# Pacing waits on the row gathers in the two light edge passes (sum and mlp)

A Trainium2 kernel in raw Bass, reviewed for correctness before it was run.

## The reference

~~~python
import numpy as np
import jax
import jax.numpy as jnp
def _softmax(x, axis=-1):
    return jax.nn.softmax(x, axis=axis)
def _gelu(x):
    return jax.nn.gelu(x, approximate=True)
def _silu(x):
    return jax.nn.silu(x)
def _sigmoid(x):
    return jax.nn.sigmoid(x)
def _layernorm(x, axis=-1, eps=1e-05):
    m = jnp.mean(x, axis=axis, keepdims=True)
    v = jnp.var(x, axis=axis, keepdims=True)
    return (x - m) / jnp.sqrt(v + eps)
def _scatter_add(tgt, idx, src, axis=0):
    return tgt.at[idx].add(src)
def _segment_sum(src, seg, n):
    return jax.ops.segment_sum(src, seg, n)
kernel_name = 'mk_gnn_resnorm_d4_gnn_r8_725115'
def setup_inputs(seed: int=0):
    np.random.seed(seed)
    _w = jnp.asarray
    def _rec_inputs():
        import jax
        import jax.numpy as jnp
        _gk = jax.random.key(seed)
        x = -0.0003713 + 1 * jax.random.normal(jax.random.fold_in(_gk, 1), (12500, 128), jnp.float32)
        src = jax.random.randint(jax.random.fold_in(_gk, 2), (200000,), 0, 12500, jnp.int32)
        dst = jax.random.randint(jax.random.fold_in(_gk, 3), (200000,), 0, 12500, jnp.int32)
        _o = jnp.argsort(dst, stable=True)
        src = src[_o]
        dst = dst[_o]
        edge_weight = jax.random.uniform(jax.random.fold_in(_gk, 13), (200000,), jnp.float32, 0.0, 0.999998)
        return (x, src, dst, edge_weight)
    x, src, dst, edge_weight = _rec_inputs()
    def _L0_gnn_setup():
        import jax, jax.numpy as jnp
        import numpy as np
        N_NODES = 12500
        N_INCID = 250000
        HIDDEN = 128
        N_HE = 12500
        key = jax.random.key(seed)
        k1, k2, k3 = jax.random.split(key, 3)
        node_feats = jax.random.normal(k1, (N_NODES, HIDDEN), dtype=jnp.float32)
        hyperedge_index = jax.random.randint(k2, (2, N_INCID), 0, N_HE, dtype=jnp.int64)
        bound = float(np.sqrt(6.0 / (HIDDEN + 1)))
        W = jax.random.uniform(k3, (1, HIDDEN), dtype=jnp.float32, minval=-bound, maxval=bound)
        return {'node_feats': node_feats, 'hyperedge_index': hyperedge_index, 'num_hyperedges': N_HE, 'W': W}
    _L0_gnn_all = _L0_gnn_setup()
    _L0_gnn_in = {k: v for k, v in _L0_gnn_all.items() if k in ('W',)}
    del _L0_gnn_all
    def _L1_gnn_setup():
        import jax, jax.numpy as jnp
        import numpy as np
        LEAKY_SLOPE = 0.2
        N_NODES = 6250
        N_EDGES = 100000
        IN_DIM = 128
        OUT_DIM = 64
        HEADS = 4
        MLP_HID = 256
        MLP_OUT = 128
        def _gat_forward(node_embeddings, src, dst, W_n, a_src, a_dst, mlp_W1, mlp_b1, mlp_W2, mlp_b2):
            N = node_embeddings.shape[0]
            h = jnp.einsum('nc,hcd->nhd', node_embeddings, W_n)
            s_src = jnp.einsum('nhd,hd->nh', h, a_src)
            s_dst = jnp.einsum('nhd,hd->nh', h, a_dst)
            e = jax.nn.leaky_relu(s_src[src] + s_dst[dst], negative_slope=LEAKY_SLOPE)
            e_max = jax.ops.segment_max(e, dst, num_segments=N)
            ex = jnp.exp(e - e_max[dst])
            den = jax.ops.segment_sum(ex, dst, num_segments=N)
            m = h[src]
            num = jax.ops.segment_sum(ex[:, :, None] * m, dst, num_segments=N)
            safe_den = jnp.where(den > 0, den, 1.0)
            head_out = jax.nn.relu(num / safe_den[:, :, None])
            concat = head_out.reshape(N, -1)
            hidden = jax.nn.relu(concat @ mlp_W1 + mlp_b1)
            return hidden @ mlp_W2 + mlp_b2
        key = jax.random.key(seed)
        ks = jax.random.split(key, 10)
        node_embeddings = jax.random.normal(ks[0], (N_NODES, IN_DIM), dtype=jnp.float32)
        src = jax.random.randint(ks[1], (N_EDGES,), 0, N_NODES, dtype=jnp.int32)
        dst = jax.random.randint(ks[2], (N_EDGES,), 0, N_NODES, dtype=jnp.int32)
        W_n = jax.random.normal(ks[3], (HEADS, IN_DIM, OUT_DIM), dtype=jnp.float32) * (1.0 / np.sqrt(IN_DIM))
        a_src = jax.random.normal(ks[4], (HEADS, OUT_DIM), dtype=jnp.float32) * (1.0 / np.sqrt(OUT_DIM))
        a_dst = jax.random.normal(ks[5], (HEADS, OUT_DIM), dtype=jnp.float32) * (1.0 / np.sqrt(OUT_DIM))
        mlp_W1 = jax.random.normal(ks[6], (HEADS * OUT_DIM, MLP_HID), dtype=jnp.float32) * (1.0 / np.sqrt(HEADS * OUT_DIM))
        mlp_b1 = jnp.zeros((MLP_HID,), dtype=jnp.float32)
        mlp_W2 = jax.random.normal(ks[7], (MLP_HID, MLP_OUT), dtype=jnp.float32) * (1.0 / np.sqrt(MLP_HID))
        mlp_b2 = jnp.zeros((MLP_OUT,), dtype=jnp.float32)
        return {'node_embeddings': node_embeddings, 'src': src, 'dst': dst, 'W_n': W_n, 'a_src': a_src, 'a_dst': a_dst, 'mlp_W1': mlp_W1, 'mlp_b1': mlp_b1, 'mlp_W2': mlp_W2, 'mlp_b2': mlp_b2}
    _L1_gnn_all = _L1_gnn_setup()
    _L1_gnn_in = {k: v for k, v in _L1_gnn_all.items() if k in ('W_n', 'a_src', 'a_dst', 'mlp_W1', 'mlp_b1', 'mlp_W2', 'mlp_b2')}
    del _L1_gnn_all
    def _L2_gnn_setup():
        import jax, jax.numpy as jnp
        import numpy as np
        N_NODES = 6250
        N_EDGES = 100000
        IN_FEAT = 128
        OUT_FEAT = 128
        key = jax.random.key(seed)
        k1, k2, k3 = jax.random.split(key, 3)
        x = jax.random.normal(k1, (N_NODES, IN_FEAT), dtype=jnp.float32)
        edge_index = jax.random.randint(k2, (2, N_EDGES), 0, N_NODES, dtype=jnp.int32)
        limit = np.sqrt(6.0 / (IN_FEAT + OUT_FEAT)).astype(np.float32)
        W = jax.random.uniform(k3, (IN_FEAT, OUT_FEAT), minval=-limit, maxval=limit, dtype=jnp.float32)
        b = jnp.zeros((OUT_FEAT,), dtype=jnp.float32)
        return {'x': x, 'edge_index': edge_index, 'W': W, 'b': b}
    _L2_gnn_all = _L2_gnn_setup()
    _L2_gnn_in = {k: v for k, v in _L2_gnn_all.items() if k in ('W', 'b')}
    del _L2_gnn_all
    def _L3_gnn_setup():
        import jax, jax.numpy as jnp
        import numpy as np
        HID = 128
        N_NODES = 6250
        N_EDGES = 75000
        def _layernorm(x, gamma, beta, eps=1e-05):
            mu = jnp.mean(x, axis=-1, keepdims=True)
            var = jnp.var(x, axis=-1, keepdims=True)
            return (x - mu) * jax.lax.rsqrt(var + eps) * gamma + beta
        key = jax.random.key(seed)
        ks = jax.random.split(key, 12)
        d = HID
        s = lambda fan_in: 1.0 / np.sqrt(fan_in)
        return {'hidden': jax.random.normal(ks[0], (N_NODES, d), dtype=jnp.float32), 'edge_index': jax.random.randint(ks[1], (2, N_EDGES), 0, N_NODES, dtype=jnp.int32), 'edge_weight': jax.random.uniform(ks[2], (N_EDGES,), dtype=jnp.float32), 'We1': jax.random.uniform(ks[3], (2 * d + 1, d), jnp.float32, -s(2 * d + 1), s(2 * d + 1)), 'be1': jnp.zeros((d,), jnp.float32), 'We2': jax.random.uniform(ks[4], (d, d), jnp.float32, -s(d), s(d)), 'be2': jnp.zeros((d,), jnp.float32), 'Wu1': jax.random.uniform(ks[5], (2 * d, d), jnp.float32, -s(2 * d), s(2 * d)), 'bu1': jnp.zeros((d,), jnp.float32), 'Wu2': jax.random.uniform(ks[6], (d, d), jnp.float32, -s(d), s(d)), 'bu2': jnp.zeros((d,), jnp.float32), 'gamma': jnp.ones((d,), jnp.float32), 'beta': jnp.zeros((d,), jnp.float32)}
    _L3_gnn_all = _L3_gnn_setup()
    _L3_gnn_in = {k: v for k, v in _L3_gnn_all.items() if k in ('We1', 'be1', 'We2', 'be2', 'Wu1', 'bu1', 'Wu2', 'bu2', 'gamma', 'beta')}
    del _L3_gnn_all
    return {'x': x, 'src': src, 'dst': dst, 'edge_weight': edge_weight, 'L0_gnn_W': _L0_gnn_in['W'], 'L1_gnn_W_n': _L1_gnn_in['W_n'], 'L1_gnn_a_src': _L1_gnn_in['a_src'], 'L1_gnn_a_dst': _L1_gnn_in['a_dst'], 'L1_gnn_mlp_W1': _L1_gnn_in['mlp_W1'], 'L1_gnn_mlp_b1': _L1_gnn_in['mlp_b1'], 'L1_gnn_mlp_W2': _L1_gnn_in['mlp_W2'], 'L1_gnn_mlp_b2': _L1_gnn_in['mlp_b2'], 'L2_gnn_W': _L2_gnn_in['W'], 'L2_gnn_b': _L2_gnn_in['b'], 'L3_gnn_We1': _L3_gnn_in['We1'], 'L3_gnn_be1': _L3_gnn_in['be1'], 'L3_gnn_We2': _L3_gnn_in['We2'], 'L3_gnn_be2': _L3_gnn_in['be2'], 'L3_gnn_Wu1': _L3_gnn_in['Wu1'], 'L3_gnn_bu1': _L3_gnn_in['bu1'], 'L3_gnn_Wu2': _L3_gnn_in['Wu2'], 'L3_gnn_bu2': _L3_gnn_in['bu2'], 'L3_gnn_gamma': _L3_gnn_in['gamma'], 'L3_gnn_beta': _L3_gnn_in['beta']}
def reference(x, src, dst, edge_weight, L0_gnn_W, L1_gnn_W_n, L1_gnn_a_src, L1_gnn_a_dst, L1_gnn_mlp_W1, L1_gnn_mlp_b1, L1_gnn_mlp_W2, L1_gnn_mlp_b2, L2_gnn_W, L2_gnn_b, L3_gnn_We1, L3_gnn_be1, L3_gnn_We2, L3_gnn_be2, L3_gnn_Wu1, L3_gnn_bu1, L3_gnn_Wu2, L3_gnn_bu2, L3_gnn_gamma, L3_gnn_beta):
    import jax
    import jax.numpy as jnp
    def _L0_gnn_ref(node_feats, hyperedge_index, num_hyperedges, W):
        import jax, jax.numpy as jnp
        import numpy as np
        N_NODES = 12500
        N_INCID = 250000
        HIDDEN = 128
        N_HE = 12500
        node_idx = hyperedge_index[0]
        he_idx = hyperedge_index[1]
        gathered = node_feats[node_idx]
        scores = jnp.einsum('ed,d->e', gathered, W[0])
        seg_max = jax.ops.segment_max(scores, he_idx, num_segments=num_hyperedges)
        seg_max = jnp.where(jnp.isfinite(seg_max), seg_max, 0.0)
        w = jnp.exp(scores - seg_max[he_idx])
        denom = jax.ops.segment_sum(w, he_idx, num_segments=num_hyperedges)
        w_norm = w / jnp.maximum(denom, 1e-20)[he_idx]
        out = jax.ops.segment_sum(w_norm[:, None] * gathered, he_idx, num_segments=num_hyperedges)
        return out
    def _L1_gnn_ref(node_embeddings, src, dst, W_n, a_src, a_dst, mlp_W1, mlp_b1, mlp_W2, mlp_b2):
        import jax, jax.numpy as jnp
        import numpy as np
        LEAKY_SLOPE = 0.2
        N_NODES = 6250
        N_EDGES = 100000
        IN_DIM = 128
        OUT_DIM = 64
        HEADS = 4
        MLP_HID = 256
        MLP_OUT = 128
        def _gat_forward(node_embeddings, src, dst, W_n, a_src, a_dst, mlp_W1, mlp_b1, mlp_W2, mlp_b2):
            N = node_embeddings.shape[0]
            h = jnp.einsum('nc,hcd->nhd', node_embeddings, W_n)
            s_src = jnp.einsum('nhd,hd->nh', h, a_src)
            s_dst = jnp.einsum('nhd,hd->nh', h, a_dst)
            e = jax.nn.leaky_relu(s_src[src] + s_dst[dst], negative_slope=LEAKY_SLOPE)
            e_max = jax.ops.segment_max(e, dst, num_segments=N)
            ex = jnp.exp(e - e_max[dst])
            den = jax.ops.segment_sum(ex, dst, num_segments=N)
            m = h[src]
            num = jax.ops.segment_sum(ex[:, :, None] * m, dst, num_segments=N)
            safe_den = jnp.where(den > 0, den, 1.0)
            head_out = jax.nn.relu(num / safe_den[:, :, None])
            concat = head_out.reshape(N, -1)
            hidden = jax.nn.relu(concat @ mlp_W1 + mlp_b1)
            return hidden @ mlp_W2 + mlp_b2
        return _gat_forward(node_embeddings, src, dst, W_n, a_src, a_dst, mlp_W1, mlp_b1, mlp_W2, mlp_b2)
    def _L2_gnn_ref(x, edge_index, W, b):
        import jax, jax.numpy as jnp
        import numpy as np
        N_NODES = 6250
        N_EDGES = 100000
        IN_FEAT = 128
        OUT_FEAT = 128
        n = x.shape[0]
        loops = jnp.arange(n, dtype=edge_index.dtype)
        src = jnp.concatenate([edge_index[0], loops])
        dst = jnpp_concat = jnp.concatenate([edge_index[1], loops])
        deg = jax.ops.segment_sum(jnp.ones_like(dst, dtype=x.dtype), dst, num_segments=n)
        dinv = jnp.where(deg > 0, jax.lax.rsqrt(deg), 0.0)
        norm = dinv[src] * dinv[dst]
        h = x @ W
        msgs = h[src] * norm[:, None]
        out = jax.ops.segment_sum(msgs, dst, num_segments=n) + b
        return jax.nn.gelu(out, approximate=False)
    def _L3_gnn_ref(hidden, edge_index, edge_weight, We1, be1, We2, be2, Wu1, bu1, Wu2, bu2, gamma, beta):
        import jax, jax.numpy as jnp
        import numpy as np
        HID = 128
        N_NODES = 6250
        N_EDGES = 75000
        def _layernorm(x, gamma, beta, eps=1e-05):
            mu = jnp.mean(x, axis=-1, keepdims=True)
            var = jnp.var(x, axis=-1, keepdims=True)
            return (x - mu) * jax.lax.rsqrt(var + eps) * gamma + beta
        src, dst = (edge_index[0], edge_index[1])
        edge_inputs = jnp.concatenate([hidden[src], hidden[dst], edge_weight[:, None]], axis=1)
        h = jax.nn.gelu(edge_inputs @ We1 + be1, approximate=False)
        messages = h @ We2 + be2
        aggregated = jax.ops.segment_sum(messages, dst, num_segments=hidden.shape[0])
        u = jnp.concatenate([hidden, aggregated], axis=1)
        u = jax.nn.gelu(u @ Wu1 + bu1, approximate=False)
        updated = u @ Wu2 + bu2
        return _layernorm(hidden + updated, gamma, beta)
    edge_index = jnp.stack([src, dst])
    x = _layernorm(x + _L0_gnn_ref(x, edge_index, 12500, L0_gnn_W), axis=-1)
    x = _layernorm(x + _L1_gnn_ref(x, src, dst, L1_gnn_W_n, L1_gnn_a_src, L1_gnn_a_dst, L1_gnn_mlp_W1, L1_gnn_mlp_b1, L1_gnn_mlp_W2, L1_gnn_mlp_b2), axis=-1)
    x = _layernorm(x + _L2_gnn_ref(x, edge_index, L2_gnn_W, L2_gnn_b), axis=-1)
    x = _layernorm(x + _L3_gnn_ref(x, edge_index, edge_weight, L3_gnn_We1, L3_gnn_be1, L3_gnn_We2, L3_gnn_be2, L3_gnn_Wu1, L3_gnn_bu1, L3_gnn_Wu2, L3_gnn_bu2, L3_gnn_gamma, L3_gnn_beta), axis=-1)
    return x
_drawn_inputs = setup_inputs
def setup_inputs(seed=0):
    import zlib
    import numpy as np
    out = dict(_drawn_inputs(seed))
    spreads = {'L1_gnn_mlp_b1': (0.0, 0.1),
     'L1_gnn_mlp_b2': (0.0, 0.1),
     'L2_gnn_b': (0.0, 0.1),
     'L3_gnn_be1': (0.0, 0.1),
     'L3_gnn_be2': (0.0, 0.1),
     'L3_gnn_bu1': (0.0, 0.413),
     'L3_gnn_bu2': (0.0, 0.1),
     'L3_gnn_gamma': (1.0, 0.2),
     'L3_gnn_beta': (0.0, 0.1)}
    factors = {'edge_weight': 53.035}
    for name, (base, spread) in spreads.items():
        noise = np.random.default_rng([zlib.crc32(name.encode()), seed]).standard_normal(out[name].shape)
        drawn = base * np.exp(spread * noise) if base else spread * noise
        out[name] = jnp.asarray(drawn.astype(out[name].dtype))
    for name, factor in factors.items():
        out[name] = (out[name] * factor).astype(out[name].dtype)
    return out
~~~

## The kernel before

This version passed the check below.

Parts that the change does not touch are left out, as marked.

~~~python
from contextlib import ExitStack
import concourse.bass as bass
from concourse import mybir
F32 = mybir.dt.float32
BF16 = mybir.dt.bfloat16
I32 = mybir.dt.int32
U8 = mybir.dt.uint8
ALU = mybir.AluOpType
ACT = mybir.ActivationFunctionType
AX = mybir.AxisListType
P = 128
N = 12500
F = 128
E = 200000
H = 4
DH = 64
NT = -(-N // P)
NP = NT * P
NLAST = N - (NT - 1) * P
NB = 16
EB = NB * P
B = -(-E // EB)
ELAST = E - (B - 1) * EB
PAD_NODE = NP - 1
RANKS = N + 4 * P + 4
TILES = -(-E // P)
GR = -(-TILES // 4)
SIZE = [min(4, TILES - 4 * g) for g in range(GR)]
QB, BASE, REL = 64, 32, 0
DRANKS = NP + 2 * P
BIG = 1.0e30
SEED = 1597463007.0
RING = 8
APART = 6
FETCHED = ([], [NB * b + NB - 1 for b in range(6, 96, APART)])
DEEP = 3
FETCHED0 = [NB * b + NB - 1 for b in range(9, 90, APART)]
W0, W1, XR = F + 1, H * DH + H + 1, F + 8
GX = 18
assert B <= P and ELAST % P == 64
def one_hot(eng, out, iota, index, weight=None):
    if weight is None:
        return eng.tensor_scalar(out, iota, index, None, ALU.is_equal)
    return eng.tensor_scalar(out, iota, index, weight, ALU.is_equal, ALU.mult)
def prog(nc, a, out, stop=99, debug=False):
    kind = "ExternalOutput" if debug else "Internal"
    def dram(name, shape, dt):
        return nc.dram_tensor(name, shape, dt, kind=kind).ap()
    wcol_d = dram("wcol_d", (P, B * NB), F32)
    pen_d = dram("pen_d", (B * NB, P + 1), F32)
    rowpen_d = dram("rowpen_d", (2, B, NB), F32)
    lrrow_d = dram("lrrow_d", (B, EB), U8)
    base_d = dram("base_d", (B, NB), I32)
    rel_d = dram("rel_d", (B, NB), I32)
    qbase_d = dram("qbase_d", (B, NB // 4), I32)
    t0_d = dram("t0_d", (NP, W0), F32)
    t1_d = dram("t1_d", (NP, W1), F32)
    t2_d = dram("t2_d", (NP, F), F32)
    t3_d = dram("t3_d", (NP, F), F32)
    xp_d = dram("xp_d", (DRANKS, XR), F32)
    bd_d = dram("bd_d", (DRANKS, F), F32)
    deg_d = dram("deg_d", (NT, 3, P), BF16)
    far_d = dram("far_d", (sum(map(len, FETCHED)), P), I32)
    lrn_d = dram("lrn_d", (NT, P), BF16)
    with ExitStack() as top:
        def sb(name, shape, dt=F32, ctx=top):
            return ctx.enter_context(nc.sbuf_tensor(name, shape, dt))
        iota = sb("iota", [P, P])
        iotap = sb("iotap", [P, 1])
        ident = sb("ident", [P, P])
        ones = sb("ones", [P, P])
        eps = sb("eps", [P, 1])
# ... lines 73 to 76 left out
        s_far = [top.enter_context(nc.semaphore(f"s_far{i}")) for i in range(DEEP)]
# ... lines 78 to 80 left out
        wb = sb("wb", [P, F], F32, first)
        num = dict(grank=sb("grank", [P, NT], I32, first), gnode=sb("gnode", [P, NT], I32, first), degn=sb("degn", [P, NT], F32, first),
                   rb=sb("rb", [1, NT], I32, first))
        hi = sb("hi", [P, B, NB], F32, first)
        lo = sb("lo", [P, B, NB], F32, first)
        s_g = [top.enter_context(nc.semaphore(f"s_ring{i}")) for i in range(RING)]
        s_in = [top.enter_context(nc.semaphore(f"s_in{i}")) for i in range(3)]
        consts = dict(s_g=s_g, landed=[0] * RING, s_in=s_in, come=[0] * 3, s_far=s_far, far=[0] * DEEP, iota=iota, iotap=iotap, ident=ident, ones=ones, eps=eps,
                      idx=idx, lr=lr, regs=regs, lrf=lrf, hi=hi, lo=lo, wb=wb, num=num)
        d = dict(pen=pen_d, rowpen=rowpen_d, lrrow=lrrow_d, wcol=wcol_d, x=t0_d[:, 0:F],
                 deg=deg_d, lrn=lrn_d, far=far_d, t1=t1_d, t2=t2_d, t3=t3_d, xp=xp_d, bd=bd_d)
        with ExitStack() as ctx:
            acc = sb("acc0", [P, 1, RANKS], F32, ctx)
            with nc.psum_tensor("hist", [NT, P], F32) as hist:
                with ExitStack() as ring:
                    rows = sb("rows0", [P, 32, 4, W0], F32, ring)
                    tables = dict(wcol=wcol_d, pen=pen_d, rowpen=rowpen_d, lrrow=lrrow_d, base=base_d, rel=rel_d, qbase=qbase_d,
                                  t0=t0_d, bd=bd_d, xp=xp_d)
                    prepare(nc, sb, acc, rows, wn, vs, consts, a, tables)
                    if stop <= 0:
                        return
                    for i, n in enumerate((16, 16, 16, 16, 8)):
                        consts["landed"][i] += 16 * n
                    edge_soft(nc, sb, 1, t0_d, acc, hist, dict(consts, rows=rows, src=a["src"]), d)
                    for i, n in enumerate((32, 32, 20, 20, 19)):
                        consts["landed"][i + 3] += 16 * n
# ... lines 107 to 116 left out
        big = sb("big", [P, 2, RANKS])
        edge_soft(nc, sb, H, t1_d, big, None, dict(consts, dn=dn, dinv=dinv, gout=gout), d)
        if debug:
            dump(nc, big[:, :, :].rearrange("p a r -> p (a r)"), dram("acc1_d", (P, 2 * RANKS), F32))
# ... lines 121 to 127 left out
        consts["flist"] = sb("flist", [33, max(map(len, FETCHED)) * P], I32)
        edge_light(nc, sb, "sum", t2_d, big, dict(consts, dn=dn, w=w, a=a), d)
        node2(nc, sb, big, dinv, w, consts, a, d)
        if stop <= 5:
            return
        edge_light(nc, sb, "mlp", t3_d, big, dict(consts, bet=w["bet"], crow=a["L3_gnn_We1"][2 * F:2 * F + 1, :]), dict(d, dst=bd_d))
        node3(nc, sb, big, gout, w, consts, a, d, out)
def prepare(nc, sb, acc, rows, wn, vs, c, a, d):
# ... lines 136 to 138 left out
    CT, NC = 14, 7
    assert NT == CT * NC and 4 * GX + 4 * CT <= 4 * 32
    flat = rows[:, :, :, :].rearrange("p g t f -> p (g t) f")
    with ExitStack() as ctx:
        def s(name, shape, dt=F32):
            return sb(name, shape, dt, ctx)
        def sem(name):
            return ctx.enter_context(nc.semaphore(name))
# ... lines 147 to 165 left out
        ti = [ctx.enter_context(nc.psum_tensor(f"ti{i}", [P, 4, P], F32)) for i in range(2)]
        tp = [ctx.enter_context(nc.psum_tensor(f"tp{i}", [P, 4, P], F32)) for i in range(2)]
        offp = ctx.enter_context(nc.psum_tensor("offp", [P, 1], F32))
        pv = ctx.enter_context(nc.psum_tensor("pv", [P, 2 * H], F32))
        side = ctx.enter_context(nc.psum_tensor("side", [P, 512], F32))
# ... lines 171 to 174 left out
        PAD, CONST, SRCF, HL, CUM, REST, BASES = range(1, 8)
# ... lines 176 to 392 left out
def dump(nc, src, dst):
    with nc.semaphore("s_dump" + dst.tensor.name) as s, nc.Block() as block:
# ... lines 395 to 402 left out
def edge_light(nc, sb, mode, table, acc, c, d):
    mlp = mode == "mlp"
    NR, NS, ND, NW = RING, 4, 4, 2
    PE, DVE, SP = mybir.EngineType.PE, mybir.EngineType.DVE, mybir.EngineType.SP
    NQ = NB // 4
    with ExitStack() as ctx:
        def s(name, shape, dt=F32):
            return sb(f"{name}_{mode}", shape, dt, ctx)
        def ps(name, shape):
            return ctx.enter_context(nc.psum_tensor(f"{name}_{mode}", shape, F32))
        def sem(name):
            return ctx.enter_context(nc.semaphore(f"{name}_{mode}"))
        rows = s("rows", [P, NR, 4, F])
        idx, lr, regs = c["idx"], c["lr"], c["regs"]
        lanes = ([], FETCHED[1] if mlp else [])
        lane = {t: (q, k) for q, tiles in enumerate(lanes) for k, t in enumerate(tiles)}
        S = s("S", [P, NS, 4, P])
# ... lines 420 to 422 left out
        if mlp:
# ... lines 424 to 427 left out
            ST = s("ST", [P, 2, 4, P])
            pre = [ps(f"pre{i}", [P, 4, P]) for i in range(2)]
            s_base = sem("s_base")
            s_edge = [sem(f"s_edge{i}") for i in range(NW)]
            s_dw = [sem(f"s_dw{i}") for i in range(ND)]
            s_st, s_ex, s_pre, s_gelu = sem("s_st"), sem("s_ex"), sem("s_pre"), sem("s_gelu")
        else:
            we2, we2T = s("we2", [P, F]), s("we2T", [P, F])
            be2, be9, betc, buc = s("be2", [P, 1]), s("be9", [P, 9]), s("betc", [P, 1]), s("buc", [P, 1])
            bu2, be3 = s("bu2", [3, F]), s("be3", [3, F])
            v9, v9r, v9p = s("v9", [9, F]), s("v9r", [9, F]), s("v9p", [9, 3, F], BF16)
            mask, degf, deg = s("mask", [9, 6]), s("degf", [NT, P]), s("deg", [NT, 3, P], BF16)
            pw = ps("pw", [P, 4, P])
            s_w, s_dd, s_p, s_pv = sem("s_w"), sem("s_dd"), sem("s_p"), sem("s_pv")
            many = [len(tiles) for tiles in FETCHED]
            fcol, fidx = s("fcol", [P, sum(many)]), s("fidx", [sum(many), P], I32)
            px = ps("px", [P, P])
            s_fx = sem("s_fx")
        flist = c["flist"]
        frow = [s(f"frow{q}", [P, DEEP, F]) for q in range(2)]
        s_far, before = [c["s_in"], c["s_far"]], [list(c["come"]), list(c["far"])]
        s_g, landed = c["s_g"], list(c["landed"])
        s_init, s_S, s_mm, s_add = sem("s_init"), sem("s_S"), sem("s_mm"), sem("s_add")
        block = ctx.enter_context(nc.Block(no_gpsimd_drain=True))
        def near(g):
            return sum(4 * g + j not in lane for j in range(SIZE[g]))
        byte = table.rearrange("n f -> (n f)").bitcast(U8).rearrange("(o x) -> o x", o=1)
        def rows_of(e, engine, q, k, p, n):
            r0 = load_values(nc, engine, flist[32 * q:32 * q + 1, k * P + p:k * P + p + n], N * F * 4)
            for i in range(n):
                e.dma_start(frow[q][p + i:p + i + 1, k % DEEP, :].bitcast(U8), byte[:, bass.ds(r0[i], F * 4)]
                            ).then_inc(s_far[q][k % DEEP], 16)
        def gathered(g):
            return s_g[g % NR], landed[g % NR] + 16 * sum(near(k) for k in range(g % NR, g + 1, NR))
        def windows(g):
            return s_dw[g % ND], 16 * sum(SIZE[k] for k in range(g % ND, g + 1, ND))
        @block.sync
        def _(e):
            if not mlp:
                a, wt = c["a"], c["w"]
                row = lambda n, k: a[n].rearrange("(o f) -> o f", o=1).broadcast_to([k, F])
                col = lambda n: a[n].rearrange("(p o) -> p o", o=1)
                e.dma_start(we2[:, :], a["L3_gnn_We2"]).then_inc(s_w, 16)
                e.dma_start(wt["wu"][:, :, :], a["L3_gnn_Wu1"].rearrange("(k p) j -> p k j", p=P)).then_inc(s_w, 16)
                e.dma_start(wt["we"][:, :, :], a["L3_gnn_We1"][0:2 * F, :].rearrange("(k p) j -> p k j", p=P)).then_inc(s_w, 16)
                e.dma_start(wt["wu2"][:, :], a["L3_gnn_Wu2"]).then_inc(s_w, 16)
                e.dma_start(wt["wg"][:, :], a["L2_gnn_W"]).then_inc(s_w, 16)
                e.dma_start(wt["bg"][:, :], row("L2_gnn_b", P)).then_inc(s_w, 16)
                for t, n in ((be2, "L3_gnn_be2"), (betc, "L3_gnn_beta"), (buc, "L3_gnn_bu1")):
                    e.dma_start(t[:, :], col(n), allow_slow_non_contiguous=True).then_inc(s_w, 16)
                for t, n, k in ((wt["be"], "L3_gnn_be1", P), (wt["bet"], "L3_gnn_beta", P), (wt["gam"], "L3_gnn_gamma", P),
                                (bu2, "L3_gnn_bu2", 3), (be3, "L3_gnn_beta", 3)):
                    e.dma_start(t[:, :], row(n, k)).then_inc(s_w, 16)
                e.wait_ge(s_fx, 3)
                e.dma_start(d["far"], fidx[:, :]).then_inc(s_dd, 16)
                e.wait_ge(s_dd, 16)
                for q in range(2):
                    if many[q]:
                        e.dma_start(flist[32 * q:32 * q + 1, 0:many[q] * P],
                                    d["far"][q * many[0]:q * many[0] + many[q], :].rearrange("t e -> (t e)").rearrange("(o x) -> o x", o=1)
                                    ).then_inc(s_dd, 16)
                listed = 16 + 16 * sum(n > 0 for n in many)
                e.wait_ge(s_dd, listed)
                e.wait_ge(s_pv, 3)
                e.dma_start(d["deg"], deg[:, :, :]).then_inc(s_dd, 16)
                e.wait_ge(s_dd, listed + 16)
                return
            e.dma_start(crowb[:, :], c["crow"].broadcast_to([P, F])).then_inc(s_base, 16)
            e.dma_start(w[:, :, :].rearrange("p b t -> p (b t)"), d["wcol"]).then_inc(s_base, 16)
            for g in range(GR):
                b, q = divmod(g, NQ)
                if q == 0:
# ... lines 500 to 508 left out
        def _(e):
            for g in range(GR):
                if g >= NR:
                    e.wait_ge(s_mm, g - NR + 1)
                b, q = divmod(g, NQ)
                for j in range(SIZE[g]):
# ... lines 515 to 517 left out
                    e.indirect_dma_start(rows[:, g % NR, j, :], None, table,
                                         bass.IndirectOffsetOnAxis(ap=idx[:, b, t:t + 1].bitcast(I32), axis=0)
                                         ).then_inc(s_g[g % NR], 16)
        if mlp:
            @block.scalar
            def _(e):
                for g in range(GR):
                    e.wait_ge(s_pre, g + 1)
                    v = rows[:, g % NR, 0:SIZE[g], :]
                    e.activation(v, v, ACT.Gelu).then_inc(s_gelu, 1)
                    k, step = divmod(g - (lanes[1][0] // 4 - 4 * APART), 4 * APART)
                    if 0 <= k < len(lanes[1]) and step * 6 < P:
                        rows_of(e, mybir.EngineType.Activation, 1, k, 6 * step, min(6, P - 6 * step))
        @block.tensor
        def _(e):
            e.wait_ge(s_init, 1)
            if not mlp:
                e.wait_ge(s_fx, 1)
                e.transpose(px[0:sum(many), :], fcol[:, :], c["ident"][:, :]).then_inc(s_fx, 1)
                wt = c["w"]
                e.wait_ge(s_w, 16 * 14)
                e.transpose(pw[:, 0, :], we2[:, :], c["ident"][:, :])
                e.transpose(pw[0:NT, 3, :], c["dn"][:, :, 0], c["ident"][:, :]).then_inc(s_p, 1)
                e.wait_ge(s_pv, 1)
                e.matmul(pw[:, 1, :], we2T[:, :], wt["wu"][:, 1, :], start=True, stop=True)
                e.matmul(pw[0:9, 2, :], be9[:, :], wt["wu"][:, 1, :], start=True, stop=True).then_inc(s_p, 1)
                e.wait_ge(s_pv, 2)
                e.matmul(pw[:, 0, 0:1], wt["wu"][:, 0, :], betc[:, :], start=True, stop=True).then_inc(s_p, 1)
            def expand(g):
                sw, nw = windows(g)
                e.wait_ge(sw, nw)
                if g >= 2:
                    e.wait_ge(s_pre, g - 1)
                e.wait_ge(s_st, g + 1)
                for j in range(SIZE[g]):
                    last = e.matmul(pre[g % 2][:, j, :], ST[:, g % 2, j, :], dw[:, g % ND, j, :], start=True, stop=True)
                last.then_inc(s_ex, 1)
            def place(g, r0):
                if g >= 2:
                    e.wait_ge(s_add, g - 1)
                e.matmul(pn[g % 2][:, :], zb[:, 0:P], zb[:, :], start=True, stop=False)
                e.wait_ge(s_S, g + 1)
                if mlp:
                    e.wait_ge(s_gelu, g + 1)
                else:
                    sg, ng = gathered(g)
                    e.wait_ge(sg, ng)
                for j in range(SIZE[g]):
                    x = rows[:, g % NR, j, :]
                    if not mlp and 4 * g + j in lane:
                        n, k = lane[4 * g + j]
                        e.wait_ge(s_far[n][k % DEEP], before[n][k % DEEP] + 16 * P * (k // DEEP + 1))
                        x = frow[n][:, k % DEEP, :]
                    last = e.matmul(pn[g % 2][:, bass.ds(r0[j], P)], x, S[:, g % NS, j, :],
                                    start=False, stop=(j == SIZE[g] - 1))
                last.then_inc(s_mm, 1)
            lag = 1 if mlp else 0
            if mlp:
                expand(0)
            for i in range(GR + lag):
                g = i - lag
                if mlp and i + 1 < GR:
                    expand(i + 1)
                if g < 0:
                    continue
                b, q = divmod(g, NQ)
                if q == 0:
                    r0 = load_values(nc, PE, regs[REL:REL + 1, b * NB:(b + 1) * NB], 3 * P)
                place(g, r0[4 * q:4 * q + 4])
        @block.vector
        def _(e):
            e.tensor_copy(iop[:, 0, :], c["iota"][:, :])
            if mlp:
                e.wait_ge(s_base, 32)
                e.tensor_copy(iop[:, 1, :], crowb[:, :])
                e.tensor_copy(iop[:, 2, :], c["bet"][:, :])
            e.memset(zb[:, :], 0.0)
            e.drain().then_inc(s_init, 1)
            if not mlp:
                for q in [q for q in range(2) if many[q]]:
                    f0, f1 = q * many[0], q * many[0] + many[q]
# ... lines 599 to 601 left out
                e.wait_ge(s_fx, 2)
                e.tensor_copy(fidx[:, :], px[0:sum(many), :])
                e.drain().then_inc(s_fx, 1)
                wt = c["w"]
# ... lines 606 to 640 left out
                parts(v9[:, :], v9p, 9)
                choose(v9r[:, :], v9p, 0, 9)
                e.tensor_copy(wt["v9"][:, :], v9r[:, :])
                e.tensor_tensor(bu2[:, :], bu2[:, :], be3[:, :], ALU.subtract)
                e.drain()
                parts(bu2[:, :], v9p[0:3, :, :], 3)
                choose(v9r[0:3, :], v9p[0:3, :, :], 3, 3)
                for j in range(4):
                    e.tensor_copy(wt["b3"][:, j, :], v9r[0:3, :])
                e.wait_ge(s_p, 3)
                e.tensor_tensor(wt["bu1"][:, :], buc[:, :], pw[:, 0, 0:1], ALU.subtract)
                e.drain()
            def spread(g):
                b, q = divmod(g, NQ)
                if q == 0:
                    e.wait_ge(s_edge[b % NW], 16 * (b // NW + 1))
                if g >= 2:
                    e.wait_ge(s_ex, g - 1)
                n = SIZE[g]
                one_hot(e, ST[:, g % 2, 0:n, :].rearrange("p t e -> p (t e)"),
                        lrb[:, b % NW, 4 * q * P:(4 * q + n) * P], c["iotap"][:, 0:1]).then_inc(s_st, 1)
            def hot(g):
                b, q = divmod(g, NQ)
                if g >= NS:
                    e.wait_ge(s_mm, g - NS + 1)
                n = SIZE[g]
                e.tensor_tensor(S[:, g % NS, 0:n, :], iop[:, 0, :].unsqueeze(1).broadcast_to([P, n, P]),
                                lr[:, b, 4 * q:4 * q + n].unsqueeze(2).broadcast_to([P, n, P]),
                                ALU.is_equal).then_inc(s_S, 1)
            def finish(g):
                sg, ng = gathered(g)
                e.wait_ge(sg, ng)
                b, q = divmod(g, NQ)
                for j in range(SIZE[g]):
                    t = 4 * q + j
                    x = rows[:, g % NR, j, :]
                    if 4 * g + j in lane:
                        n, k = lane[4 * g + j]
                        e.wait_ge(s_far[n][k % DEEP], before[n][k % DEEP] + 16 * P * (k // DEEP + 1))
                        x = frow[n][:, k % DEEP, :]
                    e.scalar_tensor_tensor(rows[:, g % NR, j, :], iop[:, 1, :], w[:, b, t:t + 1], x, ALU.mult, ALU.add)
                e.wait_ge(s_ex, g + 1)
                e.drain()
                v = rows[:, g % NR, 0:SIZE[g], :]
                e.tensor_tensor(v, v, pre[g % 2][:, 0:SIZE[g], :], ALU.add).then_inc(s_pre, 1)
            def add(g, r0):
                e.drain()
                e.wait_ge(s_mm, g + 1)
                w = acc[:, 1, bass.ds(r0, 4 * P)]
                e.tensor_tensor(w, w, pn[g % 2][:, :], ALU.add).then_inc(s_add, 1)
            def shift(u):
                t, n = unit(u)
                v = acc[:, 0, t * P:(t + n) * P].rearrange("p (t f) -> p t f", f=F)
                e.tensor_tensor(v, v, iop[:, 2, :].unsqueeze(1).broadcast_to([P, n, F]), ALU.add)
            lag = 2 if mlp else 1
            if mlp:
                spread(0)
                spread(1)
            hot(0)
            for i in range(GR + lag):
                if i + 1 < GR:
                    hot(i + 1)
                if mlp and i < GR:
                    finish(i)
                if mlp and i + 2 < GR:
                    spread(i + 2)
                if mlp and i % 15 == 8 and i // 15 < UNITS:
                    shift(i // 15)
                g = i - lag
                if g < 0:
                    continue
                if g % 16 == 0:
                    most = min(16, GR - g)
                    r0 = load_values(nc, DVE, regs[QB:QB + 1, g:g + most], N)
                add(g, r0[g % 16])
            e.drain()
    for k in range(len(FETCHED[1]) if mlp else 0):
        c["far"][k % DEEP] += 16 * P
    for g in range(GR):
        c["landed"][g % NR] += 16 * sum(not mlp or 4 * g + j not in FETCHED[1] for j in range(SIZE[g]))
CHAIN = ("score", "scoreT", "scan1", "row1", "scanI", "col1", "scan2", "row2", "scanJ", "col2", "scan3", "exp",
         "sum1", "row3", "scanT", "col3", "sum2", "row4", "scanK", "col4", "norm", "wT", "wc")
def edge_soft(nc, sb, heads, table, acc, hist, c, d):
    gat = heads > 1
    GB, last_sizes = (8, [7]) if gat else (16, [8, 8, 8, 5, 5, 5])
    TB = 4 * GB
    sizes = [GB] * ((GR - sum(last_sizes)) // GB) + last_sizes
    NBAT = len(sizes)
    first = [sum(sizes[:b]) for b in range(NBAT)]
    batch = [b for b in range(NBAT) for _ in range(sizes[b])]
    assert len(batch) == GR
    blocks = 2 if gat else 1
    wid = H * DH if gat else F
    width = W1 if gat else W0
    NR, NS, LB = 2 * GB, 2 if gat else 4, 8
    AHEAD = NR - 2
    STEPS, ROOT, LEAN = 6, 28, 1 if gat else 0
    count = [TB if gat else min(4 * n, TILES - 4 * f) for f, n in zip(first, sizes)]
    fetched = [min(4 * n, TILES - 4 * f) for f, n in zip(first, sizes)]
    PE, DVE, SP = mybir.EngineType.PE, mybir.EngineType.DVE, mybir.EngineType.SP
    ident, ones, idx, lr, regs = c["ident"], c["ones"], c["idx"], c["lr"] if heads > 1 else c["lrf"], c["regs"]
    with ExitStack() as ctx:
        def s(name, shape, dt=F32):
            return sb(f"{name}_h{heads}", shape, dt, ctx)
        def ps(name, shape):
            return ctx.enter_context(nc.psum_tensor(f"{name}_h{heads}", shape, F32))
        def sem(name):
            return ctx.enter_context(nc.semaphore(f"{name}_h{heads}"))
# ... lines 749 to 751 left out
        S = s("S", [P, NS, 4, P])
# ... lines 753 to 762 left out
        class Line:
            def __init__(self, n):
# ... lines 765 to 768 left out
                self.pen = [s(f"rp{n}_{i}", [1, 2, heads, k]) for i in range(2)]
            def part(self, x, i, j):
                return x[:, :].rearrange("o (h k) -> o h k", h=heads)[:, :, i:j]
        sized = {n: Line(n) for n in sorted(set(count), reverse=True)}
# ... lines 773 to 780 left out
        if gat:
            lrb = s("lrb", [P, 2, LB * P], U8)
            dw = s("dw", [P, 2, TB, 3 * H // 2])
            ST = s("ST", [P, 2, 4, P], BF16)
# ... lines 785 to 789 left out
        else:
# ... lines 791 to 797 left out
            HEAD, NUMBER = 44, GR - sum(last_sizes)
# ... lines 799 to 811 left out
        def landed(b):
            if NBAT - b < len(last_sizes):
                return signal(b), c["landed"][b - NBAT] + 16 * fetched[b]
            own = [fetched[k] if gat else max(0, fetched[k] - max(0, 4 * GX - 4 * first[k])) - len(apart(k)) for k in range(b % 2, b + 1, 2)]
            return signal(b), 16 * sum(own)
        def own_tiles(g):
            return 1 if gat else 0
# ... lines 819 to 833 left out
        def stages(i):
            b = 0 if i < 0 else batch[i] + 1 if i < GR else NBAT
            if b == NBAT:
                return []
# ... lines 838 to 840 left out
        def counted(i):
            return [] if gat or i < 0 else [g for g in ((2 * i, 2 * i + 1) if i < HEAD else (i + HEAD,)) if g < GR]
        @block.sync
        def _(e):
# ... lines 845 to 885 left out
        def _(e):
            for g in range(early, GR):
                if g >= NR:
                    e.wait_ge(s_mm, g - NR + 1)
# ... lines 890 to 897 left out
        def _(e):
            def caps(b):
                R, L = count[b] * heads, lines[b]
# ... lines 901 to 905 left out
            def exps(b):
                R = count[b] * heads
# ... lines 908 to 911 left out
            def weights(b):
                R = count[b] * heads
# ... lines 914 to 927 left out
            ready, scaled = 0, 0
            for i in range(-STEPS, GR):
                if gat and i == ROOT:
                    e.wait_ge(s_dn, 16)
# ... lines 932 to 951 left out
        def _(e):
# ... lines 953 to 991 left out
            def expand(g):
# ... lines 993 to 996 left out
                if 4 * g % LB == 0:
                    e.wait_ge(s_dw[m % 4], 16 * sum(min(LB, TILES - k * LB) for k in range(m % 4, m + 1, 4)))
                e.wait_ge(s_st, g + 1)
                for j in range(SIZE[g]):
# ... lines 1001 to 1025 left out
            def number():
# ... lines 1027 to 1035 left out
                last.then_inc(s_off, 1)
            for i in range(-AHEAD if gat else -STEPS, GR):
                todo = stages(i)
                for g in counted(i - 1):
# ... lines 1040 to 1057 left out
                if hist is not None and i == NUMBER:
                    number()
                if gat and i + AHEAD < GR:
                    expand(i + AHEAD)
        @block.vector
        def _(e):
# ... lines 1064 to 1075 left out
            def from_row(L, x, i, n):
                return e.tensor_copy(L.part(x, i, i + n), rp[:, 0:n * heads].rearrange("o (t h) -> o h t", h=heads))
            def to_line(L, x, i, n, last):
                if not gat:
                    return last
                e.drain()
                return e.tensor_copy(line[:, 0:n * heads].rearrange("o (t h) -> o h t", h=heads), L.part(x, i, i + n))
            def forward(L, out, x, bound, start, op):
                return e.tensor_tensor_scan(out[:, :], bound, x[:, :], start, ALU.min, op)
# ... lines 1085 to 1090 left out
            def chain_first(b, step):
# ... lines 1092 to 1094 left out
                if step == 0:
                    sg, ng = landed(b)
                    if ng > 0:
                        e.wait_ge(sg, ng)
                    if not gat and b == GX // GB and GX % GB:
                        e.wait_ge(c["s_g"][GX // 4], 16 * 4 * (GX % 4))
# ... lines 1101 to 1105 left out
                        e.drain()
                    ng = -(-fetched[b] // 4)
                    u = first[b] % NR
                    assert not gat or u + ng <= NR
                    sw = rows[:, u:min(NR, u + ng), :, wid:wid + heads]
                    sv = sc[:, 0:4 * ng, :].rearrange("p (g t) h -> p g t h", t=4)
                    if not gat:
                        last = e.tensor_copy(sv[:, 0:min(ng, NR - u)], sw)
                        if u + ng > NR:
                            last = e.tensor_copy(sv[:, NR - u:ng], rows[:, 0:u + ng - NR, :, wid:wid + heads])
                        for t in apart(b):
                            e.drain()
                            last = e.tensor_copy(sc[:, t - 4 * first[b], :], far_row(e, t)[:, wid:wid + heads])
                        last.then_inc(s_chain, 1)
                    else:
                        at0 = 4 * first[b]
                        e.tensor_copy(idx[:, :, :].rearrange("p b t -> p (b t)")[:, at0:at0 + 4 * ng].bitcast(I32)
                                      .rearrange("p (g t) -> p g t", t=4), rows[:, u:u + ng, :, W1 - 1])
                        e.wait_ge(s_ex, first[b] + sizes[b])
                        e.tensor_reduce(sc[:, 0:4 * ng, :], ex[:, 0:4 * ng, :, :].rearrange("p t k h -> p t h k"), AX.X, ALU.add)
                        e.drain()
                        e.tensor_tensor(sv, sv, sw, ALU.add)
                        e.drain()
                        e.scalar_tensor_tensor(sv, sv, 0.2, sv, ALU.mult, ALU.max).then_inc(s_chain, 1)
                if step == 1:
                    e.wait_ge(s_chain, at(b, "row1"))
                    if b == 0:
                        e.tensor_copy(L.part(L.R, 0, 1), L.part(L.I, L.k - 1, L.k))
                    else:
                        e.tensor_copy(L.part(L.R, 0, 1), old.part(old.I, k0, k0 + 1))
                    from_row(L, L.R, 1, n)
                    e.drain()
                    last = forward(L, L.I, L.R, row_pen(b)[:, 0, :, :].rearrange("o h k -> o (h k)"), -BIG, ALU.max)
                    to_line(L, L.I, 0, n, last).then_inc(s_chain, 1)
                if step == 2:
# ... lines 1141 to 1144 left out
                    e.drain()
                    e.tensor_tensor(al[:, :], L.part(L.R, 0, 1).rearrange("o h k -> o (h k)"),
                                    L.part(L.J, 0, 1).rearrange("o h k -> o (h k)"), ALU.subtract)
                    e.drain()
                    last = e.tensor_scalar(al[:, :], al[:, :], 0.0, None, ALU.min)
# ... lines 1150 to 1170 left out
            def chain_second(b, step):
# ... lines 1172 to 1193 left out
                if step == 3:
                    e.wait_ge(s_chain, at(b, "row3"))
                    before = L.part(L.T, L.k - 1, L.k) if b == 0 else old.part(old.T, k0, k0 + 1)
                    e.tensor_tensor(L.part(L.R, 0, 1).rearrange("o h k -> o (h k)"), before.rearrange("o h k -> o (h k)"),
                                    al[:, :], ALU.mult)
                    from_row(L, L.R, 1, n)
# ... lines 1200 to 1205 left out
                if step == 4:
# ... lines 1207 to 1210 left out
                    e.drain()
                    e.reciprocal(al[:, :], L.part(L.J, 0, 1).rearrange("o h k -> o (h k)"))
                    e.drain()
                    last = e.tensor_tensor(al[:, :], al[:, :], L.part(L.R, 0, 1).rearrange("o h k -> o (h k)"), ALU.mult)
                    to_line(L, L.J, 1, n, last).then_inc(s_chain, 1)
            def hot(g):
# ... lines 1217 to 1232 left out
            def number():
                n = c["num"]
                e.tensor_scalar(ntri[:, :], c["iota"][0:NT, :], c["iotap"][0:NT, 0:1], None, ALU.is_gt)
                e.tensor_scalar(node[:, :], c["iotap"][0:NT, 0:1].broadcast_to([NT, P]), float(P), None, ALU.mult)
                e.wait_ge(s_hm, GR + 1)
                e.tensor_copy(cnt[:, :], hist[:, :])
                e.drain()
# ... lines 1240 to 1299 left out
            if gat:
                spread(0)
            for i in range(-AHEAD if gat else -STEPS, GR + 1):
                if i == 0 and not gat:
                    e.wait_ge(s_list, 16)
# ... lines 1305 to 1307 left out
                if i >= 1:
                    g = i - 1
                    if g % 16 == 0:
                        r0 = load_values(nc, DVE, regs[QB:QB + 1, g:min(g + 16, GR)], N)
                    add(g, r0[g % 16])
                for b, step in todo[:-1]:
                    chain_first(b, step)
                    chain_second(b, step)
                for b, step in todo[-1:]:
                    chain_first(b, step)
                if gat and 0 <= i + 1 < GR:
                    hot(i + 1)
                for b, step in todo[-1:]:
                    chain_second(b, step)
                if not gat and 0 <= i + 1 < GR:
                    hot(i + 1)
                for g in counted(i):
# ... lines 1325 to 1327 left out
                if gat and i == ROOT + 4:
                    e.wait_ge(s_sq, 1)
                    e.tensor_copy(gout[:, :], dn[:, :, 1])
                    e.reciprocal(dinv[:, :], dinv[:, :])
                if gat and 0 <= i + 1 < GR:
                    scale(i + 1)
                if gat and 0 <= i + 1 + AHEAD < GR:
                    spread(i + 1 + AHEAD)
            e.drain()
UNITS = -(-NT // 4)
# ... lines 1338 to 1350 left out
def node0(nc, sb, acc, wn, vs, c, a, d):
    ACTE = mybir.EngineType.Activation
    ident = c["ident"]
    with ExitStack() as ctx:
        def s(name, shape, dt=F32):
            return sb(f"n0_{name}", shape, dt, ctx)
        def ps(name, shape):
            return ctx.enter_context(nc.psum_tensor(f"n0_{name}", shape, F32))
        def sem(name):
            return ctx.enter_context(nc.semaphore(f"n0_{name}"))
# ... lines 1361 to 1408 left out
        def _(e):
# ... lines 1410 to 1415 left out
            for i in range(NX):
                e.wait_ge(s_sc[i], 16 * sum(unit(u)[1] for u in range(i, UNITS, NX)))
        @block.tensor
        def _(e):
# ... lines 1420 to 1464 left out
        def _(e):
# ... lines 1466 to 1478 left out
            def normal(u):
                n = unit(u)[1]
                e.wait_ge(s_rs, u + 1)
                if u >= NX:
                    e.wait_ge(s_sc[u % NX], 16 * sum(unit(k)[1] for k in range(u % NX, u, NX)))
                for j in range(n):
                    last = e.activation(xs[u % NX][:, j, 0:F], y[u % 2][:, j, :], ACT.Identity, scale=rs[u % 2][:, j, :],
# ... lines 1486 to 1571 left out
def node1(nc, sb, big, dn, dinv, gout, c, a, d):
    ident = c["ident"]
    with ExitStack() as ctx:
        def s(name, shape, dt=F32):
            return sb(f"n1_{name}", shape, dt, ctx)
        def ps(name, shape):
            return ctx.enter_context(nc.psum_tensor(f"n1_{name}", shape, F32))
        def sem(name):
            return ctx.enter_context(nc.semaphore(f"n1_{name}"))
# ... lines 1581 to 1746 left out
CHUNKS = [range(sum(SIZES3[:k]), sum(SIZES3[:k + 1])) for k in range(len(SIZES3))]
LEAD = 2
# ... lines 1749 to 1753 left out
def node2(nc, sb, big, dinv, w, c, a, d):
    ident = c["ident"]
    with ExitStack() as ctx:
        def s(name, shape, dt=F32):
            return sb(f"n2_{name}", shape, dt, ctx)
        def ps(name, shape):
            return ctx.enter_context(nc.psum_tensor(f"n2_{name}", shape, F32))
        def sem(name):
            return ctx.enter_context(nc.semaphore(f"n2_{name}"))
# ... lines 1763 to 1923 left out
def node3(nc, sb, big, gout, w, c, a, d, out):
    ident = c["ident"]
    with ExitStack() as ctx:
        def s(name, shape, dt=F32):
            return sb(f"n3_{name}", shape, dt, ctx)
        def ps(name, shape):
            return ctx.enter_context(nc.psum_tensor(f"n3_{name}", shape, F32))
        def sem(name):
            return ctx.enter_context(nc.semaphore(f"n3_{name}"))
# ... lines 1933 to 1945 left out
        def sent(upto):
            i = upto % 12 // 3
            return s_o[i], 16 * sum(unit(k)[1] for k in range(upto + 1) if k % 12 // 3 == i)
        def count(k):
            t0, t1 = tiles(chunk(k))
            return t1 - t0
        def slot(k, second):
            base = sum(count(m) + count(m - 1) for m in range(k))
            return base + count(k) if second else base
        def first_slot(u):
# ... lines 1956 to 1973 left out
        def _(e):
# ... lines 1975 to 1981 left out
            for i in range(4):
                e.wait_ge(s_o[i], 16 * sum(unit(u)[1] for u in range(UNITS) if u % 12 // 3 == i))
        @block.tensor
        def _(e):
# ... lines 1986 to 2133 left out
_INS = ["x", "src", "dst", "edge_weight", "L0_gnn_W", "L1_gnn_W_n", "L1_gnn_a_src", "L1_gnn_a_dst",
# ... lines 2135 to 2137 left out
STOP, DEBUG = 99, False
def kernel(**inputs):
# ... lines 2140 to 2144 left out
    for name in _INS:
        v = np.ascontiguousarray(inputs[name])
        arrays[f"in_{name}"] = v
        a[name] = nc.dram_tensor(f"in_{name}", v.shape, mybir.dt.from_np(v.dtype), kind="ExternalInput").ap()
    wt = np.ascontiguousarray(np.transpose(np.asarray(inputs["L1_gnn_W_n"]), (2, 0, 1)))
    arrays["in_WnT"] = wt
    a["WnT"] = nc.dram_tensor("in_WnT", wt.shape, F32, kind="ExternalInput").ap()
# ... lines 2152 to 2154 left out
    a["aT"] = nc.dram_tensor("in_aT", at.shape, F32, kind="ExternalInput").ap()
    out = nc.dram_tensor("out_0", (N, F), F32, kind="ExternalOutput").ap()
# ... lines 2157 to 2160 left out
~~~

## The change

The light edge passes gather rows through an eight-slot ring filled by the GpSimd queue. The change makes the consumers hold back until the gather a few groups ahead has arrived, five groups ahead in the sum pass and four in the mlp pass, so that they run at a steady pace behind the DMA stream. A helper `paced` computes the wait from the existing `gathered` count. TensorE's window expansion in the mlp pass asks for only half of the later group, while `place` in the sum pass and `finish` in the mlp pass ask for all of it.

~~~diff
--- before.py
+++ after.py
@@ -36,8 +36,9 @@
 DEEP = 3
 FETCHED0 = [NB * b + NB - 1 for b in range(9, 90, APART)]
 W0, W1, XR = F + 1, H * DH + H + 1, F + 8
 GX = 18
+TRAIL = dict(sum=5, mlp=4)
 assert B <= P and ELAST % P == 64
 def one_hot(eng, out, iota, index, weight=None):
     if weight is None:
         return eng.tensor_scalar(out, iota, index, None, ALU.is_equal)
@@ -458,8 +459,13 @@
                 e.dma_start(frow[q][p + i:p + i + 1, k % DEEP, :].bitcast(U8), byte[:, bass.ds(r0[i], F * 4)]
                             ).then_inc(s_far[q][k % DEEP], 16)
         def gathered(g):
             return s_g[g % NR], landed[g % NR] + 16 * sum(near(k) for k in range(g % NR, g + 1, NR))
+        def paced(e, g, part=1):
+            k = g + TRAIL[mode]
+            if k < GR:
+                sg, ng = gathered(k)
+                e.wait_ge(sg, ng - 16 * (near(k) - near(k) // part))
         def windows(g):
             return s_dw[g % ND], 16 * sum(SIZE[k] for k in range(g % ND, g + 1, ND))
         @block.sync
         def _(e):
@@ -548,8 +554,9 @@
                 e.wait_ge(sw, nw)
                 if g >= 2:
                     e.wait_ge(s_pre, g - 1)
                 e.wait_ge(s_st, g + 1)
+                paced(e, g, 2)
                 for j in range(SIZE[g]):
                     last = e.matmul(pre[g % 2][:, j, :], ST[:, g % 2, j, :], dw[:, g % ND, j, :], start=True, stop=True)
                 last.then_inc(s_ex, 1)
             def place(g, r0):
@@ -561,8 +568,9 @@
                     e.wait_ge(s_gelu, g + 1)
                 else:
                     sg, ng = gathered(g)
                     e.wait_ge(sg, ng)
+                    paced(e, g)
                 for j in range(SIZE[g]):
                     x = rows[:, g % NR, j, :]
                     if not mlp and 4 * g + j in lane:
                         n, k = lane[4 * g + j]
@@ -669,8 +677,9 @@
                                 ALU.is_equal).then_inc(s_S, 1)
             def finish(g):
                 sg, ng = gathered(g)
                 e.wait_ge(sg, ng)
+                paced(e, g)
                 b, q = divmod(g, NQ)
                 for j in range(SIZE[g]):
                     t = 4 * q + j
                     x = rows[:, g % NR, j, :]
~~~

## The check

The check is the build for the chip, then a run in the instruction-level simulator with its race detector on. The run must end, and the outputs must be finite and agree with the reference within bounds. The ways it can end:

A. it passes
B. a data race: two accesses to the same memory (SBUF, PSUM or DRAM) that nothing orders, a PSUM bank conflict among them
C. a semaphore race: a wait that different increments can meet, or an increment or clear that is not ordered with a wait and can change what the wait sees
D. deadlock or hang: instructions wait on each other for ever, whether the build finds the cycle, the simulator stops, or the run times out
E. NaN or inf turns up in an output or on the way
F. wrong values: finite, but they differ from the reference by more than the check allows
G. a read of memory that was never written or still holds another tile's data, or an access out of bounds
H. the build refuses the kernel: no space, an operand or instruction that the hardware rules do not allow, or a check of the builder such as low-precision accumulation
I. the chip stops the program with an error

## The review, before the run

The change adds only waits: no buffer, address or arithmetic moves. The risks are a cycle of waits and the discipline of the `s_g` semaphores.

**Deadlock, sum pass.** `place(g)` waits for `gathered(g + 5)`. GpSimd issues group g+5 after `e.wait_ge(s_mm, g - NR + 1)`, which for that group is `s_mm >= g-2`. That needs place(0..g-3), which is earlier on the same engine. Safe.

**Deadlock, mlp on VectorE.** `finish(i)` waits for group i+4, whose issue needs `s_mm >= i-3`. The previous trip ran `add(i-3)`, which had already waited for `s_mm >= i-2`. Safe.

**Deadlock, mlp on TensorE.** `expand(i+1)` waits for part of group i+5, which needs `s_mm >= i-2`, that is place(0..i-3). TensorE issued `place(i-2)` one trip earlier. `expand(0)` and `expand(1)` look at groups 4 and 5, which are issued with no `s_mm` wait. Safe.

**Counts.** TILES = 1563 and GR = 391; the last group has 3 tiles. `if k < GR` bounds the lookahead. `near` leaves out the separately fetched tiles, as the existing accounting does. With `part=1` the subtraction is zero, so the wait is the full count of group k.

**Full waits on `s_g`.** All increments of groups k%8, ..., k are needed. Group k+8 cannot be issued before `s_mm >= k+1`, and place(k) comes after the wait on either engine. No foreign increment can fill the count. Safe.

**The half wait, `paced(e, g, 2)` in `expand`.** For an ordinary group near(k) = 4, so the wait value is `ng - 16 * (4 - 2)`, that is ng - 32. At g = 0 this is `s_g[4] >= landed[4] + 32`. Group 4 has four indirect DMAs, each with `.then_inc(s_g[g % NR], 16)` on that one semaphore, and GpSimd issues them with no wait between them.

The previous total is settled, so the wait needs 32 of the 64 units now in flight. Any two of the four DMAs can meet it, and so can partial counts from all four. The other increments of the group are neither before nor after the wait.

A group with a separately fetched tile has near = 3, and `3 // 2` = 1, so one of three unordered completions meets the wait. The last group behaves the same way.

The Trainium skill's "DMA: Bandwidth & Descriptors" says that an intermediate value does not tell which bytes have landed, and that descriptors sharing an engine and queue do not finish writing in order. Sharing the GpSimd queue therefore does not order the four increments.

No data depends on this wait: `expand` reads `ST` and `dw`, guarded by `s_st` and `windows(g)`. The rows are still guarded by the full wait in `finish`. The result stays right, but the semaphore use itself is ambiguous.

The visible older DMA waits take the complete count of everything that can be in flight on their semaphore. Examples are `e.wait_ge(s_w, 16 * 14)` for fourteen loads, the per-slot `s_dw`, and `s_far` with `16 * P * (k // DEEP + 1)`. This is the first visible wait that stops inside a set of concurrent increments, and a detector that examines semaphores as well as bytes should report it.

**Data and PSUM.** `pre`, `pn`, `S`, `ST` and `rows` keep their guards (`s_pre`, `s_add`, `s_mm`, `s_ex`). Extra waits cannot remove an ordering.

**Numerics, NaN, space, bounds.** These are unchanged.

The place that deserves the least trust is `paced(e, g, 2)` in `expand`, at the first mlp group. The main doubt is whether the detector accepts a partial wait on which no data rests.

A 33%, B 2%, C 60%, D 3%, E 0.5%, F 0.5%, G 0.5%, H 0.5%, I 0%

Forecast: C

## The result

The version failed with a semaphore race.

~~~text
SemaphoreRace: PE (I-152078) waits for semaphore $107 s_ring4 >= 3808, which can be met by Pool (I-140221) (incremented it to 3792), Pool (I-140224) (incremented it to 3808) and also by Pool (I-140227) (incremented it to 3824), Pool (I-140230) (incremented it to 3840): on hardware the wait may pass after either.
~~~

## The repair

A later version passed the same check. Against the failing version:

~~~diff
--- before.py
+++ after.py
@@ -454,23 +454,22 @@
             return sum(4 * g + j not in lane for j in range(SIZE[g]))
         byte = table.rearrange("n f -> (n f)").bitcast(U8).rearrange("(o x) -> o x", o=1)
         def rows_of(e, engine, q, k, p, n):
             r0 = load_values(nc, engine, flist[32 * q:32 * q + 1, k * P + p:k * P + p + n], N * F * 4)
             for i in range(n):
                 e.dma_start(frow[q][p + i:p + i + 1, k % DEEP, :].bitcast(U8), byte[:, bass.ds(r0[i], F * 4)]
                             ).then_inc(s_far[q][k % DEEP], 16)
         def gathered(g):
             return s_g[g % NR], landed[g % NR] + 16 * sum(near(k) for k in range(g % NR, g + 1, NR))
-        def paced(e, g, part=1):
-            k = g + TRAIL[mode]
-            if k < GR:
-                sg, ng = gathered(k)
-                e.wait_ge(sg, ng - 16 * (near(k) - near(k) // part))
+        def paced(e, g):
+            if g + TRAIL[mode] < GR:
+                sg, ng = gathered(g + TRAIL[mode])
+                e.wait_ge(sg, ng)
         def windows(g):
             return s_dw[g % ND], 16 * sum(SIZE[k] for k in range(g % ND, g + 1, ND))
         @block.sync
         def _(e):
             if not mlp:
                 a, wt = c["a"], c["w"]
                 row = lambda n, k: a[n].rearrange("(o f) -> o f", o=1).broadcast_to([k, F])
                 col = lambda n: a[n].rearrange("(p o) -> p o", o=1)
                 e.dma_start(we2[:, :], a["L3_gnn_We2"]).then_inc(s_w, 16)
@@ -549,19 +548,19 @@
                 e.matmul(pw[0:9, 2, :], be9[:, :], wt["wu"][:, 1, :], start=True, stop=True).then_inc(s_p, 1)
                 e.wait_ge(s_pv, 2)
                 e.matmul(pw[:, 0, 0:1], wt["wu"][:, 0, :], betc[:, :], start=True, stop=True).then_inc(s_p, 1)
             def expand(g):
                 sw, nw = windows(g)
                 e.wait_ge(sw, nw)
                 if g >= 2:
                     e.wait_ge(s_pre, g - 1)
                 e.wait_ge(s_st, g + 1)
-                paced(e, g, 2)
+                paced(e, g)
                 for j in range(SIZE[g]):
                     last = e.matmul(pre[g % 2][:, j, :], ST[:, g % 2, j, :], dw[:, g % ND, j, :], start=True, stop=True)
                 last.then_inc(s_ex, 1)
             def place(g, r0):
                 if g >= 2:
                     e.wait_ge(s_add, g - 1)
                 e.matmul(pn[g % 2][:, :], zb[:, 0:P], zb[:, :], start=True, stop=False)
                 e.wait_ge(s_S, g + 1)
                 if mlp:
~~~

## Which parts matter

Each of these was run through the same check:

- only the part of the repair at lines 558 to 558 (from `paced(e, g, 2)`) of the failing version: passed the check

## Why

The fault is the half-count wait on the gather ring. `paced` waits for `ng - 16 * (near(k) - near(k) // part)`, and `expand` calls it with `paced(e, g, 2)`. The threshold therefore stops inside a set of increments that are in flight together.

The tool's numbers can be counted out for ring slot 4.

- Before the light passes, the printed additions to `consts["landed"]` give slot 4 a total of 16·8 from `(16, 16, 16, 16, 8)`. A further 16·32 comes from `(32, 32, 20, 20, 19)` at `i + 3`, so the total is 640.
- The sum pass has no separately fetched tiles. Its groups 4, 12, ..., 388 use this slot: 49 groups of four DMAs, each adding 16, which is 3136. The final loop of `edge_light` adds this to `c["landed"]`.
- The mlp pass therefore starts slot 4 at 3776. Group 4 is the first of that pass on the slot. Its four gathers raise the semaphore to 3792, 3808, 3824 and 3840 in turn, as the message lists.
- `expand(0)` looks at k = 0 + 4. There `ng` is 3840 and near(4) is 4, so the wait is 3840 - 16·(4 - 2) = 3808, exactly the message's value.

The count agrees with the message on every semaphore value, so the reported PE wait is the one in `expand(0)`. The sum assumes that the lines left out do not add to this total, and the agreement supports that.

Each of the four DMAs carries `.then_inc(s_g[g % NR], 16)` on the same semaphore, and no visible wait between them orders their completions. If the first two finish first, they bring the value to 3808. If the last two finish first, those two do it instead. The tool says so: the wait "can be met by" the first pair "and also by" the second.

In the repair, the line that matters is `paced(e, g)` in `expand`. With `part=1`, `near(k) - near(k) // part` is zero, and the wait is the full 3840. Only all four increments together reach that value.

Nothing later can help to fill it. Group 12, the next on the slot, is issued only after `e.wait_ge(s_mm, g - NR + 1)` reaches 5, so `place(4)` must have run. On the mlp path that comes after `finish(4)`, which waits for the whole of group 4.

The run that took only that line of the repair passed, so it is sufficient. It cures the ambiguity rather than hiding it, because the semaphore value now has one meaning.

The rewritten `paced`, without the `part` argument, is tidying. With `part` always 1 it computes the same threshold as before. The calls `paced(e, g)` in `place` and `finish` asked for full counts already, and they stand unchanged in the passing version.

The message names one wait only. That the later half-count waits in `expand` have the same ambiguity follows from the same arithmetic, but no run isolates them. Nothing shown tells whether the pacing gains any time.

## On a chip

By the code, no wrong result would follow on a chip: `expand` reads only `ST` and `dw`, which `s_st` and `windows(g)` guard, and the gathered rows are still covered by the full wait in `finish`. The early or late passing of this wait would change only timing. It could do harm if anything read the rows on its strength, since the Trainium skill's "DMA: Bandwidth & Descriptors" says an intermediate semaphore value does not tell which bytes have landed.

## The review in hindsight

The forecast was right, and for the cause that the tool reports. The deciding step was working the half wait out with numbers: "At g = 0 this is `s_g[4] >= landed[4] + 32`", followed by the remark that any two of the four DMAs can meet it. The message names that semaphore and that kind of ambiguity.

It also kept the semaphore question apart from the data question. Having found that no bytes rest on the wait, it did not conclude that the wait was safe, which is where a review could have slipped to a pass.

One step was asserted rather than shown: "The previous total is settled". The code bears it out. In the sum pass every group, up to 388 on this slot, goes through `e.wait_ge(sg, ng)` in `place` before the matmuls that read its rows. The base could also have been computed as 3776 from the printed `landed` additions, which would have given 3808 before the run.

The 33% left on a pass reflected doubt about a partial wait with no data behind it. The run settles that the check reports such a wait.

## What to carry to other kernels

When a wait on a shared DMA semaphore is added or loosened, check that its threshold is the full total of everything that can add to that semaphore before the threshold is reached. A threshold part-way through a group of unordered DMAs can be met by different increments, and the check reported it here although no data depends on the wait. To pace on part of a stream, choose a point where a whole group is complete, and check that no later group can add to the same semaphore before the wait is met; here the full count of the same later group passed.
